# Two-layer vision transformer tower with expert and ternary feed-forward blocks

A Trainium2 kernel in raw Bass, and a series of changes to it. Each change is traced through the code, then its result is given.

The kernel sends 32 images through the tower as T = 11 tiles of R = 114 rows, three images of S = 38 tokens each. Each engine runs its own program, and semaphore counts order the programs: a producer's instruction raises a count, and the consumer waits for it before it touches the shared buffer or PSUM bank. The first phase embeds the patches and runs the first attention block, the `c_step` phase runs the expert layer and the second attention block as a five-stage pipeline over tiles, and the `d_step` phase runs the ternary feed-forward block as a three-stage pipeline. Most activations and weights are split into a high and a low float32r part, and `mm3` adds three partial products in PSUM. For most of them the scalar engine makes the high part and the vector engine subtracts it to get the low part.

## The inputs

The reference program's inputs, by name, type and shape:

~~~text
x: float32 [32, 3, 96, 96]
cls_tok: float32 [1, 1, 256]
L0_tok_W: float32 [256, 768]
L0_tok_b: float32 [256]
L0_tok_cls_token: float32 [1, 1, 256]
L0_tok_pos_embed: float32 [1, 37, 256]
L0_attn_Wq: float32 [256, 256]
L0_attn_Wk: float32 [256, 256]
L0_attn_Wv: float32 [256, 256]
L0_attn_Wo: float32 [256, 256]
L0_ffn_w_gate: float32 [8, 256]
L0_ffn_w_in: float32 [8, 1024, 256]
L0_ffn_w_out: float32 [8, 256, 1024]
L1_attn_Wq: float32 [256, 256]
L1_attn_bq: float32 [256]
L1_attn_Wk: float32 [256, 256]
L1_attn_bk: float32 [256]
L1_attn_Wv: float32 [128, 256]
L1_attn_bv: float32 [128]
L1_attn_Wqv: float32 [512, 256]
L1_attn_bqv: float32 [512]
L1_attn_Ws: float32 [1, 48]
L1_attn_bs: float32 [1]
L1_attn_Wf: float32 [256, 256]
L1_attn_bf: float32 [256]
L1_attn_Wr1: float32 [512, 256]
L1_attn_br1: float32 [512]
L1_attn_Wr2: float32 [256, 512]
L1_attn_br2: float32 [256]
L1_attn_g1: float32 [256]
L1_attn_b1: float32 [256]
L1_attn_g2: float32 [256]
L1_attn_b2: float32 [256]
L1_ffn_W_fc: float32 [1024, 256]
L1_ffn_ln_w: float32 [1024]
L1_ffn_ln_b: float32 [1024]
L1_ffn_W_proj: float32 [256, 1024]
~~~

## The kernel

This version passes the check below. Parts that the changes do not touch are left out, as marked.

~~~python
from contextlib import ExitStack
import numpy as np
import concourse.bass as bass
from concourse import mybir
F32 = mybir.dt.float32
F32R = mybir.dt.float32r
BF16 = mybir.dt.bfloat16
ALU = mybir.AluOpType
ACT = mybir.ActivationFunctionType
AX = mybir.AxisListType.X
B, IMG, PATCH, CIN = 32, 96, 16, 3
D, H, HD, E, HID = 256, 16, 16, 8, 1024
S = (IMG // PATCH) ** 2 + 2
G = 3
R = G * S
T = -(-B // G)
LAST_SKIP = (G * T - B) * S
P = 128
NP = CIN * PATCH * PATCH // P
DC = D // P
HC = HID // P
RK = 8
QK = 32
HF = H // 2
VW = RK * HD
VE = VW + RK + 1
EPS = 1e-5
LOG_ZERO = -30000.0
MASKED = -1e30
SCALE = HD ** -0.5
CI, CH, CB, CT, CC, CS, CK, CM = np.cumsum([0, P, HF, G, E * E, HD, HD, 4]).tolist()
CW = CM + HF * S
G1, B1, G2, B2, BQ, BK, BR1, LNB, BQV, WSQ = np.cumsum([0, 2, 2, 2, 2, 2, 2, 4, HC, 4]).tolist()
VC = WSQ + 1
TOK, POS, BV, BF, BR2, WSO, BS = np.cumsum([0, D, D, VW, D, D, HD]).tolist()
RW = BS + 1
A_P, A_QKV, A_O, A_END = np.cumsum([0, NP * D, DC * 3 * D, DC * D]).tolist()
W2 = VW + RK + H
C_QK, C_V, C_G, C_F, C_R1, C_R2, C_END = np.cumsum([0, DC * 2 * D, DC * W2, DC * E, DC * D, DC * 2 * D, 4 * D]).tolist()
CHUNK = C_END // E
PV_GROUPS = [(0, 3), (3, 3), (6, 3), (9, 3), (12, 2), (14, 2)]
GS = 12
MS = 11
def constants():
# ... lines 45 to 55 left out
    c[:, CM:] = np.tile(np.where(np.arange(S)[None, :] > (p % S)[:, None], MASKED, 0.0), (1, HF))
    return c
def stand(eng, passed):
    eng.sem_inc(passed, 1)
def since(eng, sem, value):
    if not isinstance(value, int) or value > 0:
        eng.wait_ge(sem, value)
def vit_tower(nc, x_tiles, consts, vectors, rows, w_a, w_c, wqv, w_in, w_out, fc, proj, lnw, out):
    with ExitStack() as ctx:
        def sb(name, shape, dt=F32):
            return ctx.enter_context(nc.sbuf_tensor(name, shape, dt))
        def sems(names):
            return [ctx.enter_context(nc.semaphore(n)) for n in names.split()]
# ... lines 69 to 110 left out
        mx = sb("mx", [P, 3, H * RK])
        mr = sb("mr", [P, 3, H])
        th = sb("th", [P, 6])
        grs = sb("grs", [P, T, 2])
        o1f = o1[:].rearrange("p h d -> p (h d)")
        rc, rs, rq = (o1f[:, i * 2 * D:(i + 1) * 2 * D] for i in range(3))
        x1b = raw[:, 0:T * D].rearrange("p (t d) -> p t d", t=T)
        ptf = pt[:].rearrange("p h r -> p (h r)")
        r32 = x_raw[:, 0:4 * R]
        y4 = x_raw[:, 4 * R:6 * R].rearrange("p (c r) -> p c r", c=DC)
        rh = xs[:, 0, 0:4 * R].rearrange("p (j r) -> p j r", j=4)
        rl = xs[:, 1, 0:4 * R].rearrange("p (j r) -> p j r", j=4)
        fct = wa[:, 0, 0:DC * HID].rearrange("p (c n) -> p c n", c=DC)
        projt = wa[:, 1, 0:HC * D].rearrange("p (c n) -> p c n", c=HC)
        gel = ebuf[:, 0, 0:HID]
        gw = ebuf[:, 1, 0:HID]
        bw = ebuf[:, 0, HID:HID + D]
        gth = we_h[:, 0].rearrange("p e d -> p (e d)")[:, 0:HC * R].rearrange("p (c r) -> p c r", c=HC)
        gtl = we_h[:, 1].rearrange("p e d -> p (e d)")[:, 0:HC * R].rearrange("p (c r) -> p c r", c=HC)
# ... lines 130 to 132 left out
        bk = [ctx.enter_context(nc.psum_tensor(f"bank{i}", [P, 512], F32)) for i in range(3)]
        score = ctx.enter_context(nc.psum_tensor("score", [P, 2, 512], F32))
        tb = [ctx.enter_context(nc.psum_tensor(f"tb{i}", [P, 512], F32)) for i in range(2)]
        bz = ctx.enter_context(nc.psum_tensor("bz", [P, 512], F32))
# ... lines 137 to 156 left out
        def norm_place(name, at):
            stat, rstd, normed = sems(f"{name}_stat {name}_rstd {name}_normed")
            return dict(stat=stat, rstd=rstd, normed=normed, at=small[:, at * 20:(at + 1) * 20])
        def turn_place(name):
            mm, hi, lo = sems(f"{name}_mm {name}_hi {name}_lo")
            return dict(mm=mm, hi=hi, lo=lo)
# ... lines 163 to 169 left out
        def _(sp):
            sp.dma_start(x_raw[:], x_tiles[0]).then_inc(x_in, 16)
            sp.dma_start(raw[:, A_P:A_QKV], w_a[:, A_P:A_QKV]).then_inc(wp_in, 16)
            sp.dma_start(row[:], rows).then_inc(row_in, 16)
            sp.dma_start(cst[:], consts).then_inc(cst_in, 16)
            sp.dma_start(raw[:, A_QKV:A_O], w_a[:, A_QKV:A_O]).then_inc(wqkv_in, 16)
            sp.dma_start(raw[:, A_O:A_END], w_a[:, A_O:A_END]).then_inc(wo_in, 16)
            sp.dma_start(vec[:], vectors).then_inc(vec_in, 16)
            sp.dma_start(ptf[:, 0:4 * D], wqv).then_inc(wqv_in, 16)
            def load_expert(e):
                sp.dma_start(ebuf[:, 0, :], w_in[e]).then_inc(expert_in, 16)
                sp.dma_start(ebuf[:, 1, :], w_out[e]).then_inc(expert_in, 16)
            def load_x(t):
                sp.wait_ge(x_split, 2 * t)
                sp.dma_start(x_raw[:], x_tiles[t]).then_inc(x_in, 16)
            load_expert(0)
            sp.wait_ge(wa_hi, 3)
# ... lines 187 to 207 left out
        def _(gp):
# ... lines 209 to 213 left out
            def split_x(t):
                gp.wait_ge(x_in, 16 * (t + 1))
                since(gp, patch_mm, t)
                stand(gp, gp_passed)
                gp.tensor_copy(xs[:, 0, :], x_raw[:]).then_inc(x_split, 1)
                gp.wait_ge(x_split, 2 * t + 1)
                gp.tensor_tensor(xs[:, 1, :], x_raw[:], xs[:, 0, :].bitcast(F32), ALU.subtract).then_inc(x_split, 1)
            def rstd(n, t, sem=None):
                gp.wait_ge(n["stat"], 3 * t + 3)
                gp.tensor_tensor(n["at"][0:R, 9:10], n["at"][0:R, 8:9], half[0:R], ALU.pow).then_inc(n["rstd"], 1)
# ... lines 224 to 234 left out
            def a_step_wc(t):
                a_step(t)
                part = bass.ds((t - 1) * CHUNK, CHUNK)
                gp.tensor_copy(wc[:, 0, part], raw[:, part]).then_inc(wc_split, 1)
                gp.wait_ge(wc_split, 2 * t - 1)
                gp.tensor_tensor(wc[:, 1, part], raw[:, part], wc[:, 0, part].bitcast(F32), ALU.subtract).then_inc(wc_split, 1)
            a_step_wc(1)
            with gp.Fori(2, E + 1) as t:
                a_step_wc(t)
            a_step(E + 1)
            a_step(E + 2, False)
            def c1_add(t, experts):
                for e in experts:
                    gp.wait_ge(moe_scaled, E * t + e + 1)
                    since(gp, moe_acc, E * t + e)
                    if e == 0:
                        gp.wait_ge(n1["normed"], t + 1)
                    stand(gp, gp_passed)
                    gp.tensor_tensor(h[0:R, t, :], h[0:R, t, :], scaled[0:R, e % 4, :], ALU.add).then_inc(moe_acc, 1)
            def c2_keep(t):
                gp.wait_ge(n2["normed"], t + 1)
                stand(gp, gp_passed)
                gp.tensor_tensor(x1b[0:R, t, :], x1[0:R], row[0:R, BF:BF + D], ALU.add).then_inc(x1_kept, 1)
            def c3_h(t):
                gp.wait_ge(n4["normed"], t + 1)
                gp.tensor_tensor(r2[0:R], r2[0:R], row[0:R, BR2:BR2 + D], ALU.add).then_inc(h_r2, 1)
                gp.wait_ge(h_r2, 2 * t + 1)
                stand(gp, gp_passed)
                gp.tensor_tensor(h[0:R, t, :], h[0:R, t, :], r2[0:R], ALU.add).then_inc(h_r2, 1)
            def c_step(i, first, last):
                on = [first <= k <= last for k in range(5)]
                if on[1]:
                    c1_add(i - 1, range(0, 4))
                if on[2]:
                    rstd(n2, i - 2)
                if on[0]:
                    rstd(n1, i)
                if on[2]:
                    c2_keep(i - 2)
                    rstd(n3, i - 2)
                if on[4]:
                    rstd(n4, i - 4)
                if on[1]:
                    c1_add(i - 1, range(4, E))
                if on[4]:
                    c3_h(i - 4)
# ... lines 281 to 294 left out
            def d_step(i, first, last):
                on = [first <= k <= last for k in range(3)]
                if on[0]:
                    rstd(nD, i)
                if on[1]:
                    d2(i - 1)
# ... lines 301 to 306 left out
        def _(act):
            for i, (a, b, s) in enumerate(((A_P, A_QKV, wp_in), (A_QKV, A_O, wqkv_in), (A_O, A_END, wo_in))):
                act.wait_ge(s, 16)
                act.activation(wa[:, 0, a:b], raw[:, a:b], ACT.Copy).then_inc(wa_hi, 1)
            def turn_hi(tp, xh, src, t, free=None):
                act.wait_ge(tp["mm"], t + 1)
                if free:
                    since(act, *free)
                act.activation(xh[:], src, ACT.Copy).then_inc(tp["hi"], 1)
            def two(x):
                return x.rearrange("p (c r) -> p c r", c=DC)
            def affine_hi(tp, aff, y, xh, src, g, b, t, free):
                act.wait_ge(tp["mm"], t + 1)
                since(act, tp["lo"], t)
                for c in range(DC):
                    act.activation(y[:, c, :], src[:, c, :], ACT.Identity, bias=vec[:, b + c:b + c + 1],
                                   scale=vec[:, g + c:g + c + 1]).then_inc(aff, 1)
                act.wait_ge(aff, 2 * t + 2)
                since(act, *free)
                act.activation(xh[:], y[:], ACT.Copy).then_inc(tp["hi"], 1)
            def a1_x(t):
                turn_hi(tA, xth[0], two(bk[0][:, 256:256 + 2 * R]), t, (qkv_mm, t))
            def a1_v(t):
                act.wait_ge(qkv_mm, t + 1)
                since(act, pv0_mm, t)
                act.activation(v0[0:R, :, 0:HD], bk[2][0:R, 0:D].rearrange("p (h d) -> p h d", h=H),
                               ACT.Copy).then_inc(v0_ready, 1)
            def a1_q(t):
                act.wait_ge(qkT_mm, t + 1)
                since(act, s_mm, t)
                for f in range(2):
                    act.activation(qd(f),
                                   bk[2][:, f * R:(f + 1) * R].rearrange("p (b s) -> p b s", b=G),
                                   ACT.Copy).then_inc(q_ready, 1)
            def qd(f):
                return q_exp[:, f, :, 0:S]
            def softmax_exp(n):
                act.wait_ge(shifted, 2 * n + 2)
                since(act, pt_mm, 4 * n)
                for b in range(G):
                    act.activation(p_exp[0:R, :, b * S:(b + 1) * S], sc[0:R], ACT.Exp,
                                   bias=cst[0:R, CB + b:CB + b + 1], scale=SCALE).then_inc(exps, 1)
            def pt_out(n, free):
                for g in (0, 2):
                    act.wait_ge(pt_mm, 4 * n + g + 1)
                    if g == 0:
                        since(act, *free)
                    act.activation(pt[0:R, 4 * g:4 * g + 4, :], tb[0][0:R, 0:4 * R].rearrange("p (h r) -> p h r", h=4),
                                   ACT.Copy).then_inc(pt_act, 1)
            def a2_o(t):
                turn_hi(tO, xth[1], two(bk2(1)[:, 0:2 * R]), t, (wo_mm, t))
            def expert_hi(e):
                act.wait_ge(combined, e + 1)
                act.activation(we_h[:, :, e, :], bz[:].rearrange("p (m n) -> p m n", m=DC), ACT.Copy).then_inc(we_hi, 1)
            act.wait_ge(init, 5)
            act.wait_ge(cst_in, 16)
# ... lines 363 to 380 left out
            softmax_exp(T - 1)
            pt_out(T - 1, (pv0_mm, T - 1))
            a2_o(T - 1)
            def c1_x(t):
                turn_hi(t1, xth[0], two(bk[0][:, 0:2 * R]), t, (moe_mm, 4 * t))
            def c1_gate(t):
                act.wait_ge(gate_step, GS * t + 3)
                act.activation(gl[0:R, 3, :], gl[0:R, 2, :], ACT.Exp).then_inc(gate_exp, 1)
            def c2_x(t):
                affine_hi(t2, aff2, y2, xth[1], two(tb[0][:, 0:2 * R]), G1, B1, t, (kv1_mm, t))
            def c2_q(t):
                act.wait_ge(q1_mm, t + 1)
                for f in range(2):
                    act.activation(qd(f), tb[0][:, f * R:(f + 1) * R].rearrange("p (b s) -> p b s", b=G),
                                   ACT.Identity, bias=vec[:, BQ + f:BQ + f + 1]).then_inc(q_ready, 1)
            def c2_pt(t):
                if isinstance(t, int) and t == 0:
                    pt_out(T, (pv0_mm, T))
                else:
                    pt_out(t + T, (pv1_mm, 6 * t))
            def c2_pv(t):
                for g, (h0, k) in enumerate(PV_GROUPS):
                    act.wait_ge(pv1_mm, 6 * t + g + 1)
                    if g == 0:
                        since(act, mix_step, MS * t)
                    act.activation(o1[0:R, h0:h0 + k, :],
                                   score[0:R, g % 2, 0:k * VE].rearrange("p (h d) -> p h d", h=k), ACT.Copy).then_inc(pv1_out, 1)
            def c2_mix(t):
                act.wait_ge(mix_step, MS * t + 5)
                act.activation(mx[0:R, 1, :], mx[0:R, 0, :], ACT.Exp).then_inc(mix_exp, 1)
            def c3_att(t):
                turn_hi(t3, xth[2], two(bz[:, 0:2 * R]), t, (wr1_mm, t))
            def c3_x(t):
                affine_hi(t4, aff4, y4, xth[2], two(bz[:, 0:2 * R]), G2, B2, t, (wf_mm, t + 1))
            def c3_relu(t):
                act.wait_ge(wr1_mm, t + 1)
                since(act, relu_lo, t)
                for j in range(4):
                    act.activation(r32[:, j * R:(j + 1) * R], bz[:, j * R:(j + 1) * R], ACT.Relu,
                                   bias=vec[:, BR1 + j:BR1 + j + 1]).then_inc(relu_32, 1)
            def c1_scale(t, pairs):
                for p in pairs:
                    act.wait_ge(moe_mm, 4 * t + p + 1)
                    act.wait_ge(gate_step, GS * t + GS)
                    for e in (2 * p, 2 * p + 1):
                        since(act, moe_acc, E * t + e - 3)
                        act.activation(scaled[0:R, e % 4, :], bk[1 + p % 2][0:R, (e % 2) * D:(e % 2 + 1) * D], ACT.Copy,
                                       scale=gl[0:R, 7, e:e + 1]).then_inc(moe_scaled, 1)
            def c_step(i, first, last):
                on = [first <= k <= last for k in range(5)]
                if on[1]:
                    c1_gate(i - 1)
                if on[4]:
                    c2_mix(i - 4)
                if on[1]:
                    c1_scale(i - 1, (0, 1))
                if on[3]:
                    softmax_exp(i - 3 + T)
                    c2_pt(i - 3)
                if on[4]:
                    c3_att(i - 4)
                if on[1]:
                    c1_scale(i - 1, (2, 3))
                if on[3]:
                    c2_pv(i - 3)
                if on[0]:
                    c1_x(i)
                if on[2]:
                    c2_x(i - 2)
                if on[4]:
                    c3_x(i - 4)
                if on[2]:
                    c2_q(i - 2)
                if on[4]:
                    c3_relu(i - 4)
# ... lines 456 to 461 left out
            def d1(t):
                turn_hi(tD, xth[0], two(bk[0][:, 0:2 * R]), t, (fc_mm, 2 * t))
            def d1_gelu(t):
                for q in range(2):
                    act.wait_ge(fc_mm, 2 * t + q + 1)
                    if q == 0:
                        since(act, gw_ready, t)
                    act.activation(gel[0:R, q * 512:(q + 1) * 512], bk[1 + q][0:R, :], ACT.Gelu).then_inc(gelu, 1)
            def d2_hi(t):
                for q in range(2):
# ... lines 472 to 474 left out
                    act.activation(gth[:, 4 * q:4 * q + 4, :], score[:, q, 0:4 * R].rearrange("p (c r) -> p c r", c=4),
                                   ACT.Copy).then_inc(gT_hi, 1)
            def d_step(i, first, last):
                on = [first <= k <= last for k in range(3)]
                if on[2]:
                    d2_hi(i - 2)
                if on[1]:
                    d1_gelu(i - 1)
                if on[0]:
                    d1(i)
# ... lines 485 to 491 left out
        def _(dve):
            V = nc.vector
            def norms(*places):
                for n, src, dst, t, free in places:
                    stand(dve, dve_passed)
                    V.bn_stats(n["at"][0:R, 0:6], src).then_inc(n["stat"], 1)
                for n, src, dst, t, free in places:
                    dve.wait_ge(n["stat"], 3 * t + 1)
                    stand(dve, dve_passed)
                    V.bn_aggr(n["at"][0:R, 6:8], n["at"][0:R, 0:6]).then_inc(n["stat"], 1)
                for n, src, dst, t, free in places:
                    dve.wait_ge(n["stat"], 3 * t + 2)
                    V.tensor_scalar(n["at"][0:R, 8:9], n["at"][0:R, 7:8], EPS, None, ALU.add).then_inc(n["stat"], 1)
                for n, src, dst, t, free in places:
                    dve.wait_ge(n["rstd"], t + 1)
                    since(dve, *free)
                    V.tensor_scalar(dst, src, n["at"][0:R, 6:7], n["at"][0:R, 9:10], ALU.subtract, ALU.mult).then_inc(n["normed"], 1)
            def two(x):
                return x.rearrange("p (c r) -> p c r", c=DC)
            def turn_lo(tp, xh, xl, src, t):
                dve.wait_ge(tp["hi"], t + 1)
                V.tensor_tensor(xl[:], src, xh[:].bitcast(F32), ALU.subtract).then_inc(tp["lo"], 1)
            def affine_lo(tp, y, xh, xl, t):
                dve.wait_ge(tp["hi"], t + 1)
                V.tensor_tensor(xl[:], y[:], xh[:].bitcast(F32), ALU.subtract).then_inc(tp["lo"], 1)
            dve.wait_ge(init, 5)
            dve.wait_ge(row_in, 16)
            V.tensor_tensor(row[0:R, TOK:TOK + D], row[0:R, TOK:TOK + D], row[0:R, POS:POS + D], ALU.add).then_inc(table, 1)
            for i, (a, b) in enumerate(((A_P, A_QKV), (A_QKV, A_O), (A_O, A_END))):
                dve.wait_ge(wa_hi, i + 1)
                V.tensor_tensor(wa[:, 1, a:b], raw[:, a:b], wa[:, 0, a:b].bitcast(F32), ALU.subtract).then_inc(wa_lo, 1)
            dve.wait_ge(cst_in, 16)
            V.tensor_copy(idb[:], ident).then_inc(table, 1)
            V.tensor_copy(cmask[:], cst[:, CM:CW]).then_inc(table, 1)
            def a1_embed(t):
                dve.wait_ge(patch_mm, t + 1)
                V.tensor_tensor(h[0:R, t, :], bk[0][0:R, 0:D], row[0:R, TOK:TOK + D], ALU.add).then_inc(embedded, 1)
                dve.wait_ge(embedded, t + 1)
                norms((nA, h[0:R, t, :], xn[0:R], t, (tA["mm"], t)))
            def a1_x(t):
                turn_lo(tA, xth[0], xtl[0], two(bk[0][:, 256:256 + 2 * R]), t)
# ... lines 533 to 543 left out
            def a1_k(t):
                dve.wait_ge(qkT_mm, t + 1)
                since(dve, s_mm, t)
                for f in range(2):
                    kT = bk[1][:, f * R:(1 + f) * R].unsqueeze(1).broadcast_to([P, HF, R])
                    V.tensor_tensor(k_exp[:, f], kT, hmask, ALU.mult).then_inc(k_ready, 1)
            def softmax_shift(n):
# ... lines 551 to 555 left out
                for f in range(2):
                    V.tensor_tensor(sc[0:R, f * HF:(f + 1) * HF, :], s[:, f],
                                    smax[0:R, f * HF:(f + 1) * HF].unsqueeze(2).broadcast_to([R, HF, S]),
                                    ALU.subtract).then_inc(shifted, 1)
            def pt_out(n, free):
                for g in (1, 3):
                    dve.wait_ge(pt_mm, 4 * n + g + 1)
                    if g == 1:
                        since(dve, *free)
                    V.tensor_copy(pt[0:R, 4 * g:4 * g + 4, :],
                                  tb[1][0:R, 0:4 * R].rearrange("p (h r) -> p h r", h=4)).then_inc(pt_dve, 1)
            def a2_o(t):
                dve.wait_ge(pv0_mm, t + 1)
# ... lines 569 to 574 left out
            def a2_lo(t):
                turn_lo(tO, xth[1], xtl[1], two(bk2(1)[:, 0:2 * R]), t)
            def a2_res(t):
                dve.wait_ge(wo_mm, t + 1)
                V.tensor_tensor(h[0:R, t, :], bk2(1)[0:R, 256:512], h[0:R, t, :], ALU.add).then_inc(res0, 1)
            def expert_lo(e):
                dve.wait_ge(we_hi, e + 1)
                V.tensor_tensor(we_l[:, :, e, :], bz[:].rearrange("p (m n) -> p m n", m=DC),
                                we_h[:, :, e, :].bitcast(F32), ALU.subtract).then_inc(we_lo, 1)
            a1_embed(0)
            a1_x(0)
# ... lines 586 to 605 left out
            bl = tmp[:, 3 * VW:3 * VW + 4]
            V.tensor_scalar(bl, cst[:, CK:CK + 4], vec[:, WSQ:WSQ + 1], float(QK) ** -0.5, ALU.mult, ALU.mult).then_inc(table, 1)
            dve.wait_ge(table, 7)
            for c in range(4):
                V.tensor_scalar(tmp[:, 3 * VW + 4 + 4 * c:3 * VW + 8 + 4 * c], bl, vec[:, BQV + c:BQV + c + 1], None,
                                ALU.mult).then_inc(table, 1)
            dve.wait_ge(prep_mm, 1)
            V.tensor_copy(wv[:, :, VW + RK:W2], bz[:, 0:2 * H].rearrange("p (c h) -> p c h", c=DC)).then_inc(prep, 1)
            V.tensor_scalar(cb[:], bz[:, 2 * H:3 * H], row[:, BS:BS + 1], None, ALU.add).then_inc(prep, 1)
            def a_step(t, expert):
                softmax_shift(t - 1)
# ... lines 617 to 636 left out
            def place1(t):
                dve.wait_ge(res0, t + 1)
                return n1, h[0:R, t, :], xn[0:R], t, (t1["mm"], t) if not isinstance(t, int) or t else (tA["mm"], T)
            def place2(t):
                dve.wait_ge(moe_acc, E * t + E)
                return n2, h[0:R, t, :], x1[0:R], t, (x1_kept, t)
            def place3(t):
                dve.wait_ge(n2["normed"], t + 1)
                return n3, x1[0:R], x2[0:R], t, (t2["mm"], t)
            def place4(t):
                dve.wait_ge(wf_mm, t + 1)
                dve.wait_ge(x1_kept, t + 1)
                since(dve, h_r2, 2 * t)
                V.tensor_tensor(r2[0:R], bz[0:R, 256:512], x1b[0:R, t, :], ALU.add).then_inc(r2_ready, 1)
                dve.wait_ge(r2_ready, t + 1)
                return n4, r2[0:R], x3[0:R], t, (t4["mm"], t)
            def c1_x(t):
                turn_lo(t1, xth[0], xtl[0], two(bk[0][:, 0:2 * R]), t)
# ... lines 655 to 682 left out
                    ins = V.scalar_tensor_tensor(g[:, 5, :], g[:, 4, :], 1.5, g[:, 3, :], ALU.is_lt, ALU.mult)
                elif k == 9:
                    ins = V.tensor_reduce(g[:, 6, 0:1], g[:, 5, :], AX, ALU.add)
                elif k == 10:
                    ins = V.reciprocal(g[:, 6, 1:2], g[:, 6, 0:1])
                else:
                    ins = V.tensor_scalar(g[:, 7, :], g[:, 5, :], g[:, 6, 1:2], None, ALU.mult)
                ins.then_inc(gate_step, 1)
            def c2_x(t):
                affine_lo(t2, y2, xth[1], xtl[1], t)
            def c2_k(t):
                dve.wait_ge(kv1_mm, t + 1)
                for f in range(2):
                    kT = tb[1][:, f * R:(1 + f) * R].unsqueeze(1).broadcast_to([P, HF, R])
                    V.scalar_tensor_tensor(k_exp[:, f], kT, vec[:, BK + f:BK + f + 1], hmask,
                                           ALU.add, ALU.mult).then_inc(k_ready, 1)
            def c2_v(t):
                since(dve, pv1_mm, 6 * t)
                V.tensor_tensor(v1[0:R, 0:VE - 1], tb[1][0:R, 2 * R:2 * R + VE - 1], vtab[0:R], ALU.add).then_inc(v1_ready, 1)
                V.tensor_tensor(qvs[0:R, t, :], tb[1][0:R, 2 * R + VE - 1:2 * R + W2], cb[0:R], ALU.add).then_inc(v1_ready, 1)
            def c2_pt(t):
                if isinstance(t, int) and t == 0:
                    pt_out(T, (pv0_mm, T))
                else:
                    pt_out(t + T, (pv1_mm, 6 * t))
            def mix(t, k):
                def over(x):
                    return x.unsqueeze(2).broadcast_to([R, H, RK])
# ... lines 711 to 742 left out
                    since(dve, t3["mm"], t)
                    if isinstance(t, int) and t == 0:
                        dve.wait_ge(tO["mm"], T)
                    ins = V.tensor_reduce(att[0:R].rearrange("p (h d) -> p h d", h=H), o.rearrange("p h r d -> p h d r"),
                                          AX, ALU.add)
                ins.then_inc(mix_step, 1)
            def c3_att(t):
                turn_lo(t3, xth[2], xtl[2], two(bz[:, 0:2 * R]), t)
            def c3_x(t):
                affine_lo(t4, y4, xth[2], xtl[2], t)
            def c3_relu(t):
                dve.wait_ge(relu_32, 4 * t + 4)
                since(dve, wr2_mm, t)
                V.tensor_copy(rh[:], r32.rearrange("p (j r) -> p j r", j=4)).then_inc(relu_hi, 1)
                dve.wait_ge(relu_hi, t + 1)
                V.tensor_tensor(rl[:], r32.rearrange("p (j r) -> p j r", j=4), rh[:].bitcast(F32), ALU.subtract).then_inc(relu_lo, 1)
            def c3_res(t):
                dve.wait_ge(wr2_mm, t + 1)
                dve.wait_ge(h_r2, 2 * t + 2)
                V.tensor_tensor(h[0:R, t, :], bz[0:R, 0:D], h[0:R, t, :], ALU.add).then_inc(res1, 1)
            def c_step(i, first, last):
                on = [first <= k <= last for k in range(5)]
                for k in range(GS):
                    if on[1]:
                        gate(i - 1, k)
                    if on[4] and k < MS - 2:
                        mix(i - 4, k)
                if on[3]:
                    softmax_shift(i - 3 + T)
                if on[4]:
                    mix(i - 4, MS - 2)
                    mix(i - 4, MS - 1)
                if on[3]:
                    c2_pt(i - 3)
                if on[4]:
                    c3_att(i - 4)
                norms(*([place2(i - 2)] if on[2] else []), *([place1(i)] if on[0] else []))
                norms(*([place3(i - 2)] if on[2] else []), *([place4(i - 4)] if on[4] else []))
                if on[0]:
                    c1_x(i)
                if on[2]:
                    c2_x(i - 2)
                if on[4]:
                    c3_x(i - 4)
                if on[2]:
                    c2_k(i - 2)
                    c2_v(i - 2)
                if on[4]:
                    c3_relu(i - 4)
                    c3_res(i - 4)
            c_step(0, 0, 0)
            dve.wait_ge(fc_in, 32)
            for i in range(2):
                V.tensor_reduce(th[:, i:i + 1], ebuf[:, i, :], AX, ALU.add, apply_absolute_value=True).then_inc(tern, 1)
            dve.wait_ge(tern_mm, 1)
            V.tensor_scalar(th[:, 2:4], tb[0][:, 0:2], 0.5 / (D * HID), 0.5e-6, ALU.mult, ALU.add).then_inc(tern, 1)
            dve.wait_ge(tern, 3)
            V.tensor_scalar(th[:, 4:6], th[:, 2:4], -1.0, None, ALU.mult).then_inc(tern, 1)
            dve.wait_ge(tern, 4)
            dve.wait_ge(wo_mm, T)
            for i in range(2):
                V.tensor_scalar(wa[:, i, 0:HC * D], ebuf[:, i, :], th[:, 4 + i:5 + i], None, ALU.is_lt).then_inc(tern, 1)
            dve.wait_ge(tern, 6)
            for i in range(2):
                V.scalar_tensor_tensor(wa[:, i, 0:HC * D], ebuf[:, i, :], th[:, 2 + i:3 + i],
                                       wa[:, i, 0:HC * D].bitcast(F32), ALU.is_gt, ALU.subtract).then_inc(tern, 1)
            for i in range(1, 5):
                c_step(i, 0, i)
            with dve.Fori(5, T) as i:
                c_step(i, 0, 4)
            for i in range(T, T + 4):
                c_step(i, i - T + 1, 4)
            def d1_norm(t):
                dve.wait_ge(res1, t + 1)
                norms((nD, h[0:R, t, :], xn[0:R], t, (tD["mm"], t) if not isinstance(t, int) or t else (t1["mm"], T)))
            def d1_x(t):
                turn_lo(tD, xth[0], xtl[0], two(bk[0][:, 0:2 * R]), t)
            def d2_norm(t):
                st = mx[0:R, 0, 0:12]
                for q in range(2):
                    dve.wait_ge(gelu, 2 * t + q + 1)
                    V.bn_stats(st[:, 6 * q:6 * q + 6], gel[0:R, q * 512:(q + 1) * 512]).then_inc(g_stat, 1)
                dve.wait_ge(g_stat, 4 * t + 2)
                stand(dve, dve_passed)
                V.bn_aggr(mr[0:R, 0, 0:2], st).then_inc(g_stat, 1)
                dve.wait_ge(g_stat, 4 * t + 3)
                V.tensor_scalar(grs[0:R, t, 0:1], mr[0:R, 0, 1:2], EPS, None, ALU.add).then_inc(g_stat, 1)
                since(dve, gT_mm, 2 * t)
                V.scalar_tensor_tensor(gw[0:R], gel[0:R], mr[0:R, 0, 0:1], lnwt[0:R], ALU.subtract, ALU.mult).then_inc(gw_ready, 1)
            def d2_lo(t):
                for q in range(2):
                    dve.wait_ge(gT_hi, 2 * t + q + 1)
                    V.tensor_tensor(gtl[:, 4 * q:4 * q + 4, :], score[:, q, 0:4 * R].rearrange("p (c r) -> p c r", c=4),
                                    gth[:, 4 * q:4 * q + 4, :].bitcast(F32), ALU.subtract).then_inc(gT_lo, 1)
            def d2_out(t):
                dve.wait_ge(proj_mm, t + 1)
                dve.wait_ge(hb_ready, t + 1)
                dve.wait_ge(g_rstd, t + 1)
                V.scalar_tensor_tensor(h[0:R, t, :], tb[0][0:R, 0:D], grs[0:R, t, 1:2], h[0:R, t, :],
                                       ALU.mult, ALU.add).then_inc(done, 1)
            dve.wait_ge(pv1_mm, 6 * T)
            V.tensor_copy(pt[:, 0:HC, :], vec[:, LNB:LNB + HC].unsqueeze(2).broadcast_to([P, HC, R])).then_inc(tern, 1)
            dve.wait_ge(tern_mm, 2)
            V.tensor_copy(bw[0:R], tb[1][0:R, 0:D]).then_inc(bw_ready, 1)
            dve.wait_ge(lnw_in, 16)
            def d_step(i, first, last):
                on = [first <= k <= last for k in range(3)]
                if on[2]:
                    d2_lo(i - 2)
                if on[0]:
                    d1_norm(i)
                if on[1]:
                    d2_norm(i - 1)
                if on[2]:
                    d2_out(i - 2)
                if on[0]:
                    d1_x(i)
            for i in range(3):
                d_step(i, 0, i)
            with dve.Fori(3, T) as i:
                d_step(i, 0, 2)
            for i in range(T, T + 2):
                d_step(i, i - T + 1, 2)
        @block.tensor
        def _(pe):
            def mm3(dst, lh, ll, rh_, rl_, first, last):
                pe.matmul(dst, lh, rh_, start=first, stop=False)
                pe.matmul(dst, lh, rl_, start=False, stop=False)
                return pe.matmul(dst, ll, rh_, start=False, stop=last)
            def product(dst, xh, xl, w, at, width, cols):
                a, b = cols
                for c in range(DC):
                    o = at + c * width
                    last = mm3(dst, xh[:, c, :], xl[:, c, :], w[:, 0, o + a:o + b], w[:, 1, o + a:o + b], c == 0, c == DC - 1)
                return last
            def turned(dst, x):
                for c in range(DC):
                    last = pe.transpose(dst[:, c * R:(c + 1) * R], x[0:R, c * P:(c + 1) * P], cst[0:R, CI:CI + R])
                return last
            def turn(tp, dst, x, ready, t):
                pe.wait_ge(ready, t + 1)
                turned(dst, x).then_inc(tp["mm"], 1)
            def a1_patch(t):
                pe.wait_ge(x_split, 2 * t + 2)
# ... lines 887 to 892 left out
            def a1_x(t):
                turn(tA, bk[0][:, 256:256 + 2 * R], xn, nA["normed"], t)
            def a1_qkv(t):
                pe.wait_ge(tA["lo"], t + 1)
                since(pe, k_ready, 2 * t)
                since(pe, q_ready, 2 * t)
                product(bk[1][0:R, :], xth[0], xtl[0], wa, A_QKV, 3 * D, (0, 2 * D))
                product(bk[2][0:R, 0:D], xth[0], xtl[0], wa, A_QKV, 3 * D, (2 * D, 3 * D)).then_inc(qkv_mm, 1)
            def a1_qkT(t):
                pe.wait_ge(roped, t + 1)
                pe.wait_ge(v0_ready, t + 1)
                turned(bk[2][:, 0:2 * R], rq[:, 0:D])
                turned(bk[1][:, 0:2 * R], rq[:, D:2 * D]).then_inc(qkT_mm, 1)
# ... lines 906 to 934 left out
            def a2_o(t):
                turn(tO, bk2(1)[:, 0:2 * R], att, o_ready, t)
            def a2_wo(t):
                pe.wait_ge(tO["lo"], t + 1)
                product(bk2(1)[0:R, 256:512], xth[1], xtl[1], wa, A_O, D, (0, D)).then_inc(wo_mm, 1)
            def combine(e, m):
                if m == 0:
# ... lines 942 to 989 left out
            a2_o(T - 1)
            a2_wo(T - 1)
            def c1_x(t):
                turn(t1, bk[0][:, 0:2 * R], xn, n1["normed"], t)
            def c1_gate(t):
                pe.wait_ge(t1["lo"], t + 1)
                product(bk[0][0:R, 256:256 + E], xth[0], xtl[0], wc, C_G, E, (0, E)).then_inc(gate_mm, 1)
            def c1_moe(t, pairs):
                for p in pairs:
                    if p >= 2:
                        pe.wait_ge(moe_scaled, E * t + 2 * (p - 1))
                    for c in range(DC):
                        last = mm3(bk[1 + p % 2][0:R, :], xth[0][:, c, :], xtl[0][:, c, :],
                                   we_h[:, c, 2 * p:2 * p + 2, :].rearrange("p e d -> p (e d)"),
                                   we_l[:, c, 2 * p:2 * p + 2, :].rearrange("p e d -> p (e d)"), c == 0, c == DC - 1)
                    last.then_inc(moe_mm, 1)
            def c2_x(t):
                since(pe, pt_act, 2 * (t + T))
                since(pe, pt_dve, 2 * (t + T))
                turn(t2, tb[0][:, 0:2 * R], x2, n3["normed"], t)
            def c2_qkv(t):
                pe.wait_ge(t2["lo"], t + 1)
                for j in range(4):
                    for c in range(DC):
# ... lines 1014 to 1016 left out
                    if j == 1:
                        last.then_inc(q1_mm, 1)
                product(tb[1][0:R, 2 * R:2 * R + W2], xth[1], xtl[1], wc, C_V, W2, (0, W2)).then_inc(kv1_mm, 1)
            def c2_pv(t):
                pe.wait_ge(pt_act, 2 * (t + T) + 2)
# ... lines 1022 to 1030 left out
            def c3_att(t):
                since(pe, res1, t)
                pe.wait_ge(mix_step, MS * t + MS)
                turned(bz[:, 0:2 * R], att).then_inc(t3["mm"], 1)
            def c3_wf(t):
                pe.wait_ge(t3["lo"], t + 1)
                product(bz[0:R, 256:512], xth[2], xtl[2], wc, C_F, D, (0, D)).then_inc(wf_mm, 1)
            def c3_x(t):
                turn(t4, bz[:, 0:2 * R], x3, n4["normed"], t)
            def c3_r1(t):
                pe.wait_ge(t4["lo"], t + 1)
                for j in range(4):
                    for c in range(DC):
# ... lines 1044 to 1047 left out
            def c3_r2(t):
                pe.wait_ge(relu_lo, t + 1)
                for j in range(4):
                    o = C_R2 + j * D
                    last = mm3(bz[0:R, 0:D], rh[:, j, :], rl[:, j, :], wc[:, 0, o:o + D], wc[:, 1, o:o + D], j == 0, j == 3)
                last.then_inc(wr2_mm, 1)
            def c_step(i, first, last):
                on = [first <= k <= last for k in range(5)]
                if on[1]:
                    c1_gate(i - 1)
                if on[3]:
                    scores(i - 3 + T, False)
                if on[1]:
                    c1_moe(i - 1, (0, 1, 2, 3))
                if on[3]:
                    turn_p(i - 3 + T)
                if on[4]:
                    c3_att(i - 4)
                if on[3]:
                    c2_pv(i - 3)
                if on[4]:
                    c3_wf(i - 4)
                if on[0]:
                    c1_x(i)
                if on[2]:
                    c2_x(i - 2)
                if on[4]:
                    c3_x(i - 4)
                if on[2]:
                    c2_qkv(i - 2)
                if on[4]:
                    c3_r1(i - 4)
                    c3_r2(i - 4)
# ... lines 1081 to 1083 left out
            pe.wait_ge(pt_act, 2 * T)
            pe.matmul(tb[0][:, 0:2], ones[:], th[:, 0:2], start=True, stop=True).then_inc(tern_mm, 1)
            pe.wait_ge(tern, 3)
            for i in range(1, 5):
# ... lines 1088 to 1096 left out
            def d1_x(t):
                turn(tD, bk[0][:, 0:2 * R], xn, nD["normed"], t)
            def d1_fc(t):
                pe.wait_ge(tD["lo"], t + 1)
                since(pe, gelu, 2 * t)
                for q in range(2):
                    for c in range(DC):
                        w = fct[:, c, q * 512:(q + 1) * 512]
                        pe.matmul(bk[1 + q][0:R, :], xth[0][:, c, :], w, start=(c == 0), stop=False)
                        last = pe.matmul(bk[1 + q][0:R, :], xtl[0][:, c, :], w, start=False, stop=(c == DC - 1))
                    last.then_inc(fc_mm, 1)
            def d2_turn(t):
                pe.wait_ge(gw_ready, t + 1)
                since(pe, gT_lo, 2 * t)
                for q in range(2):
                    for c in range(4):
                        k = 4 * q + c
                        last = pe.transpose(score[:, q, c * R:(c + 1) * R], gw[0:R, k * P:(k + 1) * P], cst[0:R, CI:CI + R])
                    last.then_inc(gT_mm, 1)
            def d2_proj(t):
                pe.wait_ge(gT_lo, 2 * t + 2)
                since(pe, done, t)
                for c in range(HC):
                    pe.matmul(tb[0][0:R, 0:D], gth[:, c, :], projt[:, c, :], start=(c == 0), stop=False)
                    last = pe.matmul(tb[0][0:R, 0:D], gtl[:, c, :], projt[:, c, :], start=False, stop=(c == HC - 1))
                last.then_inc(proj_mm, 1)
            def d_step(i, first, last):
                on = [first <= k <= last for k in range(3)]
                if on[2]:
                    d2_turn(i - 2)
                if on[1]:
                    d1_fc(i - 1)
                if on[2]:
                    d2_proj(i - 2)
                if on[0]:
                    d1_x(i)
            for i in range(3):
                d_step(i, 0, i)
            with pe.Fori(3, T) as i:
                d_step(i, 0, 2)
            for i in range(T, T + 2):
                d_step(i, i - T + 1, 2)
def lay_out(i):
# ... lines 1140 to 1142 left out
    def chunks(w, c):
        return w.reshape(c, P, -1).transpose(1, 0, 2).reshape(P, -1)
    def column(v, c):
        return v.reshape(c, P).T
# ... lines 1147 to 1155 left out
    rows[:R, TOK:TOK + D] = np.tile(tok, (G, 1))
    rows[:R, POS:POS + D] = np.tile(pos, (G, 1))
# ... lines 1158 to 1160 left out
    vectors = np.concatenate(
        [column(a["L1_attn_g1"], 2), column(a["L1_attn_b1"], 2), column(a["L1_attn_g2"], 2), column(a["L1_attn_b2"], 2),
         column(a["L1_attn_bq"], 2), column(a["L1_attn_bk"], 2), column(a["L1_attn_br1"], 4), column(a["L1_ffn_ln_b"], HC),
         column(a["L1_attn_bqv"], 4), np.tile(ws[:QK], 4)[:, None]], 1)
# ... lines 1165 to 1178 left out
def kernel(**inputs):
# ... lines 1180 to 1183 left out
    args = [nc.dram_tensor(k, v.shape, mybir.dt.from_np(v.dtype), kind="ExternalInput").ap() for k, v in arrays.items()]
    out = nc.dram_tensor("out_0", (B * S, D), F32, kind="ExternalOutput").ap()
# ... lines 1186 to 1189 left out
~~~

## The check

Each version is built for the chip and then run in the instruction-level simulator with its race detector on. The run must end, and the outputs must be finite and agree with the reference within bounds. A version can fail by a data race (a PSUM bank conflict among them), a semaphore race, a deadlock, NaN or inf, wrong values, a read of memory that it has not written, or a refusal by the build. The simulator fills memory that was never written with NaN and refuses most reads of bytes that still belong to an earlier tile.

## Change 1, to the kernel above

~~~diff
--- before.py
+++ after.py
@@ -785,11 +785,10 @@
                 if on[4]:
                     c3_x(i - 4)
                 if on[2]:
+                    c2_v(i - 2)
                     c2_k(i - 2)
-                    c2_v(i - 2)
                 if on[4]:
                     c3_relu(i - 4)
-                    c3_res(i - 4)
             c_step(0, 0, 0)
             dve.wait_ge(fc_in, 32)
             for i in range(2):
@@ -806,12 +805,12 @@
             for i in range(2):
                 V.scalar_tensor_tensor(wa[:, i, 0:HC * D], ebuf[:, i, :], th[:, 2 + i:3 + i],
                                        wa[:, i, 0:HC * D].bitcast(F32), ALU.is_gt, ALU.subtract).then_inc(tern, 1)
-            for i in range(1, 5):
+            for i in range(1, 6):
                 c_step(i, 0, i)
-            with dve.Fori(5, T) as i:
-                c_step(i, 0, 4)
-            for i in range(T, T + 4):
-                c_step(i, i - T + 1, 4)
+            with dve.Fori(6, T) as i:
+                c_step(i, 0, 5)
+            for i in range(T, T + 5):
+                c_step(i, i - T + 1, 5)
             def d1_norm(t):
                 dve.wait_ge(res1, t + 1)
                 norms((nD, h[0:R, t, :], xn[0:R], t, (tD["mm"], t) if not isinstance(t, int) or t else (t1["mm"], T)))
@@ -996,8 +995,7 @@
                 product(bk[0][0:R, 256:256 + E], xth[0], xtl[0], wc, C_G, E, (0, E)).then_inc(gate_mm, 1)
             def c1_moe(t, pairs):
                 for p in pairs:
-                    if p >= 2:
-                        pe.wait_ge(moe_scaled, E * t + 2 * (p - 1))
+                    since(pe, moe_scaled, E * t + 2 * (p - 1))
                     for c in range(DC):
                         last = mm3(bk[1 + p % 2][0:R, :], xth[0][:, c, :], xtl[0][:, c, :],
                                    we_h[:, c, 2 * p:2 * p + 2, :].rearrange("p e d -> p (e d)"),
~~~

The change puts `c2_v` ahead of `c2_k`, drops the `c3_res` call from the vector engine's `c_step`, runs that engine's steps to stage index 5, and makes `c1_moe` wait on `moe_scaled` for every pair. Two things are to be checked: whether `c2_v` reads `tb[1]` only after `kv1_mm` reaches `t + 1`, and whether `c3_res` runs for every tile, so that `res1` reaches each awaited count.

`c2_v(t)` reads `tb[1]` twice, once for `v1` and once for `qvs`, and the wait in front of those reads is `since(dve, pv1_mm, 6 * t)`. The line `dve.wait_ge(kv1_mm, t + 1)` stands in `c2_k`, which now follows. At step 2, t is 0 and `since` emits nothing for the value 0, so both reads come straight after `affine_lo(t2, ...)`. That `affine_lo` raises `t2["lo"]` to 1, the count that `c2_qkv(0)` awaits before its matmuls write `tb[1]`. The count covers the instruction ahead of the two reads and says nothing about the reads.

The tensor engine's writes and the `qvs` read of `tb[1]` are therefore unordered on one bank and can fall at the same time, which the Trainium skill's page on PSUM calls a collision. `v1` and `qvs` are also taken before this tile's values exist.

`c3_res` carries `.then_inc(res1, 1)` and is no longer called. `c3_att(1)` at step 5 awaits `res1` at 1 and would stall, but step 2 is met first.

Verdict: it fails with a data race.

Result: the version failed with a data race.

~~~text
PsumBankConflict: PSUM bank conflict (core 0): PE WRITE(tb1) and the earlier DVE READ(tb1) both use PSUM bank 6, partitions 0-31, and nothing orders them: the earlier instruction is DVE instruction #305 and engine PE is only synchronized with DVE instructions through #303. Two engines may not access one 2048-byte PSUM bank within the same 32-partition quadrant at the same time, reads included and whether or not their bytes overlap (here partitions 0-113 on DVE and 0-127 on PE): the bank is one single-ported RAM per partition and the hardware does not arbitrate. On trn2 the NEFF runs to completion and NRT reports TRAINIUM_NC_ERROR_TYPE_PSUM_COLLISION (NRT_EXEC_COMPLETED_WITH_ERR, code 1004), a colliding read can return corrupted data and a colliding Activation or DVE write is mostly dropped; measured for every pairing of a PE write, an Activation read or write and a DVE read or write in one block, clean across quadrants and across banks. Order the two with a semaphore wait, or put them on different banks. (neuron-cc's scheduler fences such pairs, in a pass concourse does not run; Tile serializes the accesses to each PSUM bank.)
[cut]
~~~

## Change 2, to the kernel above

~~~diff
--- before.py
+++ after.py
@@ -117,7 +117,6 @@
         x1b = raw[:, 0:T * D].rearrange("p (t d) -> p t d", t=T)
         ptf = pt[:].rearrange("p h r -> p (h r)")
         r32 = x_raw[:, 0:4 * R]
-        y4 = x_raw[:, 4 * R:6 * R].rearrange("p (c r) -> p c r", c=DC)
         rh = xs[:, 0, 0:4 * R].rearrange("p (j r) -> p j r", j=4)
         rl = xs[:, 1, 0:4 * R].rearrange("p (j r) -> p j r", j=4)
         fct = wa[:, 0, 0:DC * HID].rearrange("p (c n) -> p c n", c=DC)
@@ -315,15 +314,15 @@
                 act.activation(xh[:], src, ACT.Copy).then_inc(tp["hi"], 1)
             def two(x):
                 return x.rearrange("p (c r) -> p c r", c=DC)
-            def affine_hi(tp, aff, y, xh, src, g, b, t, free):
+            def affine_hi(tp, aff, xh, src, g, b, t, free):
                 act.wait_ge(tp["mm"], t + 1)
                 since(act, tp["lo"], t)
                 for c in range(DC):
-                    act.activation(y[:, c, :], src[:, c, :], ACT.Identity, bias=vec[:, b + c:b + c + 1],
+                    act.activation(y2[:, c, :], src[:, c, :], ACT.Identity, bias=vec[:, b + c:b + c + 1],
                                    scale=vec[:, g + c:g + c + 1]).then_inc(aff, 1)
                 act.wait_ge(aff, 2 * t + 2)
                 since(act, *free)
-                act.activation(xh[:], y[:], ACT.Copy).then_inc(tp["hi"], 1)
+                act.activation(xh[:], y2[:], ACT.Copy).then_inc(tp["hi"], 1)
             def a1_x(t):
                 turn_hi(tA, xth[0], two(bk[0][:, 256:256 + 2 * R]), t, (qkv_mm, t))
             def a1_v(t):
@@ -387,7 +386,7 @@
                 act.wait_ge(gate_step, GS * t + 3)
                 act.activation(gl[0:R, 3, :], gl[0:R, 2, :], ACT.Exp).then_inc(gate_exp, 1)
             def c2_x(t):
-                affine_hi(t2, aff2, y2, xth[1], two(tb[0][:, 0:2 * R]), G1, B1, t, (kv1_mm, t))
+                affine_hi(t2, aff2, xth[1], two(tb[0][:, 0:2 * R]), G1, B1, t, (kv1_mm, t))
             def c2_q(t):
                 act.wait_ge(q1_mm, t + 1)
                 for f in range(2):
@@ -411,7 +410,7 @@
             def c3_att(t):
                 turn_hi(t3, xth[2], two(bz[:, 0:2 * R]), t, (wr1_mm, t))
             def c3_x(t):
-                affine_hi(t4, aff4, y4, xth[2], two(bz[:, 0:2 * R]), G2, B2, t, (wf_mm, t + 1))
+                affine_hi(t4, aff4, xth[2], two(bz[:, 0:2 * R]), G2, B2, t, (wf_mm, t + 1))
             def c3_relu(t):
                 act.wait_ge(wr1_mm, t + 1)
                 since(act, relu_lo, t)
@@ -511,9 +510,9 @@
             def turn_lo(tp, xh, xl, src, t):
                 dve.wait_ge(tp["hi"], t + 1)
                 V.tensor_tensor(xl[:], src, xh[:].bitcast(F32), ALU.subtract).then_inc(tp["lo"], 1)
-            def affine_lo(tp, y, xh, xl, t):
+            def affine_lo(tp, xh, xl, t):
                 dve.wait_ge(tp["hi"], t + 1)
-                V.tensor_tensor(xl[:], y[:], xh[:].bitcast(F32), ALU.subtract).then_inc(tp["lo"], 1)
+                V.tensor_tensor(xl[:], y2[:], xh[:].bitcast(F32), ALU.subtract).then_inc(tp["lo"], 1)
             dve.wait_ge(init, 5)
             dve.wait_ge(row_in, 16)
             V.tensor_tensor(row[0:R, TOK:TOK + D], row[0:R, TOK:TOK + D], row[0:R, POS:POS + D], ALU.add).then_inc(table, 1)
@@ -689,7 +688,7 @@
                     ins = V.tensor_scalar(g[:, 7, :], g[:, 5, :], g[:, 6, 1:2], None, ALU.mult)
                 ins.then_inc(gate_step, 1)
             def c2_x(t):
-                affine_lo(t2, y2, xth[1], xtl[1], t)
+                affine_lo(t2, xth[1], xtl[1], t)
             def c2_k(t):
                 dve.wait_ge(kv1_mm, t + 1)
                 for f in range(2):
@@ -749,7 +748,7 @@
             def c3_att(t):
                 turn_lo(t3, xth[2], xtl[2], two(bz[:, 0:2 * R]), t)
             def c3_x(t):
-                affine_lo(t4, y4, xth[2], xtl[2], t)
+                affine_lo(t4, xth[2], xtl[2], t)
             def c3_relu(t):
                 dve.wait_ge(relu_32, 4 * t + 4)
                 since(dve, wr2_mm, t)
~~~

The change removes the buffer `y4` and makes both affine steps, the one for `t2` and the one for `t4`, write and read `y2`. Two things are to be checked: whether the `t4` activations write `y2` only after the vector engine's `t2` `affine_lo` has read it, and whether the next step's `t2` activations write `y2` only after the `t4` `affine_lo` has read it.

`c3_x(0)` first runs at step 4, and the scalar engine's `c_step` puts it after `c2_x(2)`. `c2_x(2)` ends in the Copy that reads `y2` and raises `t2["hi"]` to 3. `affine_hi` for `t4` then awaits `t4["mm"]` at 1, its `since(act, tp["lo"], t)` emits nothing for 0, and its first Identity writes `y2[:, 0, :]`. The preceding wait on `aff2` at 6 covers the two Identity writes of `t2`, not the Copy. `t4["mm"]` follows from `n4["normed"]`, which does not depend on the Copy.

So the write of `y2` is unordered behind the Copy's read on the same engine; the Trainium skill's page on ScalarE says that back-to-back ACTIVATEs overlap. A chip is exposed too: the vector engine finishes `place4(0)`'s norm before `affine_lo(t2, ...)` for tile 2, so `y2` can change before that read.

`c2_x(3)` awaits `t2["mm"]` at 4. The tensor engine raises it after `c3_r1(0)`, which awaits `t4["lo"]` at 1, so the second place is ordered.

Verdict: it fails with a data race.

Result: the version failed with a data race.

~~~text
RaceCondition: Single-core race (core 0)
WRITE(y2) without proper synchronization with prior op READ(y2) which is Activation instruction #199, but this WRITE is only synchronized with Activation instructions through #198.
Prior Instruction I-1001 : ACT Activation wait:S[kv1_mm]>=2 out=[dt.float32r@xth1_set:[[228, 128], [1, 228]]] in=[dt.float32@y2_set:[[228, 128], [1, 228]], 0, 1, 0] func=ActivationFunctionType.Copy  update:S[c2T_hi]++1
Current Instruction I-1003 : ACT Activation wait:S[c3T_mm]>=1 out=[dt.float32@y2_set:[[228, 128], [1, 114]]] in=[dt.float32@bz_set:[[512, 128], [1, 114]], dt.float32@vec_set+6:[[29, 128], [1, 1]], dt.float32@vec_set+4:[[29, 128], [1, 1]], 0] func=ActivationFunctionType.Identity  update:S[aff4]++1
~~~

## Change 3, to the kernel above

~~~diff
--- before.py
+++ after.py
@@ -847,12 +847,12 @@
             dve.wait_ge(lnw_in, 16)
             def d_step(i, first, last):
                 on = [first <= k <= last for k in range(3)]
+                if on[1]:
+                    d2_norm(i - 1)
                 if on[2]:
                     d2_lo(i - 2)
                 if on[0]:
                     d1_norm(i)
-                if on[1]:
-                    d2_norm(i - 1)
                 if on[2]:
                     d2_out(i - 2)
                 if on[0]:
@@ -1122,11 +1122,10 @@
                 last.then_inc(proj_mm, 1)
             def d_step(i, first, last):
                 on = [first <= k <= last for k in range(3)]
-                if on[2]:
-                    d2_turn(i - 2)
                 if on[1]:
                     d1_fc(i - 1)
                 if on[2]:
+                    d2_turn(i - 2)
                     d2_proj(i - 2)
                 if on[0]:
                     d1_x(i)
~~~

The change moves `d2_norm(i - 1)` to the front of the vector engine's `d_step` and issues `d1_fc(i - 1)` before `d2_turn(i - 2)` on the tensor engine. Two things are to be checked: whether the `gelu` and `gT_mm` counts that `d2_norm` awaits are reachable before `d2_lo(i - 2)` runs, and whether `gw` is rewritten only after `d2_turn(i - 2)` has read it.

At step i the vector engine opens with `d2_norm(i - 1)`, which awaits `gelu` at 2i and `gT_mm` at 2(i - 1). On the tensor engine `d1_fc(i - 1)` awaits `tD["lo"]` at i and `gelu` at 2(i - 1), and `d2_turn(i - 2)` awaits `gw_ready` at i - 1 and `gT_lo` at 2(i - 2); step i - 1 raises all four. `fc_mm` thus reaches 2i and `gT_mm` 2(i - 1) ahead of `d2_proj(i - 2)`, the first to need `d2_lo(i - 2)`. On the scalar engine `d2_hi(i - 2)` takes `score` from `d2_turn(i - 2)` and refills `gth`, last read by `d2_proj(i - 3)`. `d1_gelu(i - 1)` then needs `fc_mm` at 2i and `gw_ready` at i - 1. Both awaited counts arrive without `d2_lo(i - 2)`.

`gw` is written after `since(dve, gT_mm, 2 * t)` with t = i - 1. `d2_turn(i - 2)` reaches that count on its eighth transpose, and the Trainium skill's page on TensorE has matmuls complete in program order, so all eight reads of `gw` are over.

Verdict: it passes the check.

Result: the version passed the check.
